# A change to a kernel

A Trainium2 kernel in Tile for eight cores. Each change is traced through the code before it is run; then its result is given, and at the end why.

## The inputs

From the reference program:

~~~python
kernel_name = 'mk_xattn_ffn_d1_seqx_r8_136057'
~~~

The reference program's inputs, by name, type and shape, before any split over the cores:

~~~text
x: bfloat16 [16, 128, 256]
ctx_1024: bfloat16 [16, 128, 128]
fside_BxSx2_0: bfloat16 [16, 128, 2]
L0_xattn_Wq: bfloat16 [256, 256]
L0_xattn_Wkv: bfloat16 [128, 512]
L0_xattn_Wout: bfloat16 [256, 256]
L0_xattn_bout: bfloat16 [256]
L0_ffn_W1: bfloat16 [1024, 256]
L0_ffn_b1: bfloat16 [1024]
L0_ffn_W2: bfloat16 [256, 1024]
L0_ffn_b2: bfloat16 [256]
L0_ffn_s_act1: bfloat16 [1]
L0_ffn_s_act2: bfloat16 [1]
~~~

## The kernel

This version passes the check below.

~~~python
import math
import concourse.bass as bass
from concourse import mybir
from concourse.libnrt import PhysicalAddress, get_dma_mask_from_physical, logical_to_physical_core_id
F32 = mybir.dt.float32
BF16 = mybir.dt.bfloat16
I32 = mybir.dt.int32
I16 = mybir.dt.int16
ALU = mybir.AluOpType
ACTF = mybir.ActivationFunctionType
AX = mybir.AxisListType
MAGIC = 1.5 * 2.0**23
NB = 2
CORES = ("core_a", "core_b", "hbm")
GROUPS = [list(range(8))]
SCALE = 1.0 / math.sqrt(8.0)
DEN_LO, DEN_HI = 1e-15, 1e15
def input_shard_spec():
    return {
        "x": (CORES, None, None),
        "ctx_1024": (CORES, None, None),
        "fside_BxSx2_0": (CORES, None, None),
        "L0_ffn_W1": (CORES, None),
        "L0_ffn_W2": (None, CORES),
    }
def kernel(tc, ins, outs):
    nc = tc.nc
    x, ctx, pos = ins["x"], ins["ctx_1024"], ins["fside_BxSx2_0"]
    Wq, Wkv, Wout, bout = (ins["L0_xattn_" + k] for k in ("Wq", "Wkv", "Wout", "bout"))
    W1, b1, W2, b2 = (ins["L0_ffn_" + k] for k in ("W1", "b1", "W2", "b2"))
    s1, s2 = ins["L0_ffn_s_act1"], ins["L0_ffn_s_act2"]
    out = outs[0]
    v, act, pool, pe = nc.vector, nc.scalar, nc.gpsimd, nc.tensor
    with (
        tc.tile_pool(name="sb", bufs=1) as sb,
        tc.tile_pool(name="work", bufs=2) as wk,
        tc.tile_pool(name="psl", bufs=1, space=bass.MemoryType.PSUM) as psl,
        tc.tile_pool(name="psm", bufs=1, space=bass.MemoryType.PSUM) as psm,
    ):
        def T(shape, dt, name):
            return sb.tile(shape, dt, name=name)
        lgn = [0]
        def lg_tile(shape, dt, name):
            lgn[0] += 1
            return psl.tile(shape, dt, name=f"{name}_{lgn[0]}", offset=4096 * (lgn[0] % 2))
        def mm_ps(shape, dt, name, bank="M"):
            if bank == "lg":
                return lg_tile(shape, dt, name)
            return psm.tile(shape, dt, name=name, tag="bank" + bank)
        x_sb = T([128, NB, 256], BF16, "x_sb")
        ctx_sb = T([128, NB, 128], BF16, "ctx_sb")
        pos_sb = T([128, NB, 2], BF16, "pos_sb")
        wq_sb = T([128, 2, 256], BF16, "wq_sb")
        wkv_sb = T([128, 512], BF16, "wkv_sb")
        wo_sb = T([128, 2, 256], BF16, "wo_sb")
        w12 = T([128, 2, 256], BF16, "w12")
        b1_sb = T([8, 128], BF16, "b1_sb")
        b2_sb = T([128, 256], BF16, "b2_sb")
        bo_sb = T([128, 256], BF16, "bo_sb")
        ss = T([128, 2], BF16, "ss")
        ident = T([128, 128], BF16, "ident")
        m16 = T([128, 4, 4], BF16, "m16")
        m4 = T([128, 4], BF16, "m4")
        mask = T([128, 4, 128], BF16, "mask")
        neg192 = T([128, 256], BF16, "neg192")
        neg128 = T([128, 128], BF16, "neg128")
        ones_row = T([2, 128], BF16, "ones_row")
        ones = T([128, 128], BF16, "ones")
        c3 = T([128, 256], BF16, "c3")
        c128 = T([128, 1], F32, "c128")
        c192 = T([128, 1], F32, "c192")
        magic = T([128, 2], F32, "magic")
        mhalf = T([128, 1], F32, "mhalf")
        s24 = T([24, 3, 8], BF16, "s24")
        s8 = T([24, 8], BF16, "s8")
        sel = T([24, 8, 128], BF16, "sel")
        vaug = T([128, NB, 32, 9], BF16, "vaug")
        avs, avt = {}, {}
        def av_bank(b, bank, bank3=None):
            n = 24 if bank3 else 32
            av = mm_ps([128, n, 9], F32, f"av{b}", bank)
            avs[b] = [av[:, 8 * i:8 * i + 8] for i in range(n // 8)]
            avt[b] = [(0, n, av)]
        def av_bank3(b, bank):
            av = mm_ps([128, 8, 9], F32, f"avl{b}", bank)
            avs[b].append(av)
            avt[b].append((24, 32, av))
        def av_of(b, lo, hi):
            for a, z, tl in avt[b]:
                if a <= lo and hi <= z:
                    return tl[:, lo - a:hi - a]
        def constants():
            v.memset(neg192[:], -192.0)
            v.memset(neg128[:], -128.0)
            pool.memset(ident[:], 1.0)
            pool.affine_select(out=ident[:], in_=ident[:], pattern=[[-1, 128]], base=0,
                               channel_multiplier=1, compare_op=ALU.is_equal, fill=0.0)
            v.memset(m16[:], 1.0)
            pool.affine_select(out=m16[:], in_=m16[:], pattern=[[-32, 4], [-8, 4]], base=0,
                               channel_multiplier=1, compare_op=ALU.is_ge, fill=0.0)
            pool.affine_select(out=m16[:], in_=m16[:], pattern=[[32, 4], [8, 4]], base=7,
                               channel_multiplier=-1, compare_op=ALU.is_ge, fill=0.0)
            v.memset(ones_row[:], 1.0)
            v.memset(c128[:], 128.0)
            v.memset(c192[:], 192.0)
            v.memset(magic[:, 0:1], MAGIC)
            v.memset(magic[:, 1:2], -MAGIC)
            v.memset(mhalf[:], -0.5)
            v.memset(vaug[:, :, :, 8:9], 1.0)
            v.memset(s24[:], 1.0)
            pool.affine_select(out=s24[:], in_=s24[:], pattern=[[-8, 3], [-1, 8]], base=0,
                               channel_multiplier=1, compare_op=ALU.is_equal, fill=0.0)
            v.tensor_reduce(out=m4[:], in_=m16[:].rearrange("p g j -> p j g"), axis=AX.X, op=ALU.max)
            pool.tensor_copy(mask[:], m4[:].unsqueeze(2).to_broadcast([128, 4, 128]))
            v.tensor_reduce(out=s8[:], in_=s24[:].rearrange("p i t -> p t i"), axis=AX.X, op=ALU.max)
        def dm(n, bank="M"):
            warm(n, mm_ps([128, 256], F32, "dm", bank)[:])
        def dmlg(n):
            warm(n, lg_tile([128, 256], F32, "dml")[:])
        def warm(n, dst):
            for _ in range(n):
                pe.matmul(dst, lhsT=neg128[:], rhs=neg192[:], start=True, stop=True)
        ang = T([128, NB, 2, 2, 2, 2], F32, "ang")
        angk = T([128, NB, 2, 8], F32, "angk")
        sck = T([128, NB, 2, 16, 8], BF16, "sck")
        scq = T([128, NB, 2, 16, 8], BF16, "scq")
        def angles():
            pos_bc = pos_sb[:].unsqueeze(3).to_broadcast([128, NB, 2, 2])
            for c in range(2):
                for f in range(2):
                    v.tensor_scalar(out=ang[:, :, c, :, f], in0=pos_bc, scalar1=(1.0, 0.01)[f] / (2 * math.pi),
                                    scalar2=(0.25, 0.0)[c], op0=ALU.mult, op1=ALU.add)
            angv = ang[:].rearrange("n b c p f s -> n b c (p f s)")
            v.tensor_scalar(out=angk[:], in0=angv, scalar1=MAGIC, scalar2=-MAGIC, op0=ALU.add, op1=ALU.add)
            v.tensor_tensor(out=angk[:], in0=angv, in1=angk[:], op=ALU.subtract)
            for b in range(NB):
                act.activation(sck[:, b], angk[:, b].unsqueeze(2).to_broadcast([128, 2, 16, 8]), ACTF.Sin, scale=2 * math.pi)
        def scale_tables(eng, b):
            eng.tensor_scalar(out=scq[:, b], in0=sck[:, b], scalar1=rstd[:, b:b + 1], scalar2=None, op0=ALU.mult)
        xn = T([128, NB, 256], BF16, "xn")
        mv = T([128, NB, 2], F32, "mv")
        rstd = T([128, NB], F32, "rstd")
        sts = T([128, NB, 6], F32, "sts")
        def ln1_aggr(b):
            v.bn_aggr(mv[:, b], sts[:, b])
        def ln1_rstd(b):
            v.tensor_scalar(out=rstd[:, b:b + 1], in0=mv[:, b, 1:2], scalar1=1e-5, scalar2=None, op0=ALU.add)
            pool.tensor_tensor(out=rstd[:, b:b + 1], in0=rstd[:, b:b + 1], in1=mhalf[:], op=ALU.pow)
        def ln1(b):
            ln1_aggr(b)
            ln1_rstd(b)
        def center(eng, b):
            eng.tensor_scalar(out=xn[:, b], in0=x_sb[:, b], scalar1=mv[:, b, 0:1], scalar2=None, op0=ALU.subtract)
        tabs = T([128, NB, 2, 2, 128], BF16, "tabs")
        xT = T([128, NB, 2, 128], BF16, "xT")
        cT = T([128, NB, 128], BF16, "cT")
        kblk = T([128, NB, 2, 4, 128], BF16, "kblk")
        qprod = T([128, NB, 2, 2, 128], BF16, "qprod")
        kprod = T([128, NB, 2, 2, 128], BF16, "kprod")
        kr = T([128, NB, 2, 128], BF16, "kr")
        wks = T([128, 256], BF16, "wks")
        wqs = T([128, 512], BF16, "wqs")
        wq_flat = wq_sb[:].rearrange("p k m -> p (k m)")
        def swap(eng, dst, src, s):
            d = dst.rearrange("p (m s) -> p m s", s=2)[:, :, s:s + 1]
            o = src.rearrange("p (m s) -> p m s", s=2)[:, :, 1 - s:2 - s]
            if s == 0:
                eng.tensor_scalar(out=d, in0=o, scalar1=-1.0, scalar2=None, op0=ALU.mult)
            else:
                eng.tensor_copy(d, o)
        def tables(b, which, bank="M"):
            tps = mm_ps([128, len(which), 2, 128], BF16, f"tabps{b}{which[0]}", bank)
            for n, i in enumerate(which):
                for c in range(2):
                    pe.transpose(tps[:, n, c], (scq, sck)[i][:, b, c].rearrange("n r d -> n (r d)"), ident[:])
            return tps
        def k_tables(bank):
            tps = mm_ps([128, NB, 2, 128], BF16, "ktabps", bank)
            for b in range(NB):
                for c in range(2):
                    pe.transpose(tps[:, b, c], sck[:, b, c].rearrange("n r d -> n (r d)"), ident[:])
            return tps
        def x_transpose(b, bank="M"):
            xtp = mm_ps([128, 2, 128], BF16, f"xtp{b}", bank)
            for k in range(2):
                pe.transpose(xtp[:, k], xn[:, b, k * 128:(k + 1) * 128], ident[:])
            return xtp
        def k_proj(ps, b, t):
            for s in range(2):
                pe.matmul(ps[:, s], lhsT=(wkv_sb, wks)[s][:, t * 128:(t + 1) * 128], rhs=cT[:, b], start=True, stop=True)
        def q_proj(ps, b, t):
            for s in range(2):
                for k in range(2):
                    w = wq_flat if s == 0 else wqs[:]
                    pe.matmul(ps[:, s], lhsT=w[:, k * 256 + t * 128:k * 256 + (t + 1) * 128], rhs=xT[:, b, k],
                              start=(k == 0), stop=(k == 1))
        def rot(dst, ps, b, i, t, tab=None):
            v.tensor_tensor(out=dst[:, b, t], in0=ps, in1=tabs[:, b, i] if tab is None else tab, op=ALU.mult)
        def rot2(dst, ps, b, i):
            v.tensor_tensor(out=dst[:, b], in0=ps, in1=tabs[:, b, i].unsqueeze(1).to_broadcast([128, 2, 2, 128]), op=ALU.mult)
        qr = T([128, NB, 2, 128], BF16, "qr")
        def q_add(b, t0, t1):
            v.tensor_tensor(out=qr[:, b, t0:t1], in0=qprod[:, b, t0:t1, 0], in1=qprod[:, b, t0:t1, 1], op=ALU.add)
        def k_add(b, t0, t1, eng=v):
            eng.tensor_tensor(out=kr[:, b, t0:t1], in0=kprod[:, b, t0:t1, 0], in1=kprod[:, b, t0:t1, 1], op=ALU.add)
        def k_mask(eng, b, t0, t1):
            n = t1 - t0
            eng.tensor_tensor(out=kblk[:, b, t0:t1], in0=kr[:, b, t0:t1].unsqueeze(2).to_broadcast([128, n, 4, 128]),
                              in1=mask[:].unsqueeze(1).to_broadcast([128, n, 4, 128]), op=ALU.mult)
        def v_proj(b, bank="M"):
            vps = mm_ps([128, 256], F32, f"vps{b}", bank)
            pe.matmul(vps[:], lhsT=cT[:, b], rhs=wkv_sb[:, 256:512], start=True, stop=True)
            return vps
        def v_copy(eng, b, vps):
            (eng.tensor_copy if eng is v else eng.copy)(vaug[:, b, :, 0:8], vps[:].rearrange("n (h e) -> n h e", e=8))
        mx = T([128, 2], BF16, "mx")
        mxall = T([128, 8, 2], BF16, "mxall")
        wpay = T([128, 512], BF16, "wpay")
        w1a = T([128, 8, 256], BF16, "w1a")
        w2a = T([128, 8, 256], BF16, "w2a")
        sf = T([128, 2], F32, "sf")
        rsf = T([128, 2], F32, "rsf")
        s1sq = T([128, 2], F32, "s1sq")
        sw = T([128, 2], F32, "sw")
        inv = T([128, 2], F32, "inv")
        sc = T([128, 2], F32, "sc")
        isc = T([128, 2], F32, "isc")
        cc = T([128, 1], F32, "cc")
        b2i = T([128, 256], I32, "b2i")
        b1f = T([128, 8], F32, "b1f")
        b1i = T([128, 8], I32, "b1i")
        b1p = T([128, 3, 8], BF16, "b1p")
        b1T = T([24, 128], BF16, "b1T")
        def bcast(dst, src, stream):
            with tc.collective(replica_groups=GROUPS, shared_outs=[dst], sems=1, stream=stream) as c:
                (recv,) = c.sems
                c.remote_dma_broadcast_einops(dst, src, remote_sem=recv, repeat="R p f -> S p R f")
                c.wait_inc(recv, 16, acquire=[dst])
        opened = {}
        def open_coll(stream, dsts, sems):
            opened[stream] = tc.collective(replica_groups=GROUPS, shared_outs=dsts, sems=sems, stream=stream)
            return opened[stream].__enter__()
        def close_coll(stream):
            opened.pop(stream).__exit__(None, None, None)
        def open_mx():
            opened["c_mx"] = open_coll("mx", [mxall[:]], 1)
        def send_mx():
            c = opened.pop("c_mx")
            c.remote_dma_broadcast_einops(mxall[:], mx[:], remote_sem=c.sems[0], repeat="R p f -> S p R f")
            c.wait_inc(c.sems[0], 16, acquire=[mxall[:]])
            close_coll("mx")
        def open_w():
            opened["c_w"] = open_coll("w", [w1a[:], w2a[:]], 2)
        def absmax_w(i, eng=v):
            eng.tensor_reduce(out=mx[:, i:i + 1], in_=w12[:, i], axis=AX.X, op=ALU.max, apply_absolute_value=True)
        def scales_pre():
            pool.tensor_copy(sf[:], ss[:])
            pool.memset(ones[:], 1.0 / 128.0)
            pool.memset(c3[:], 3.0 / 256.0)
            pool.tensor_tensor(out=s1sq[:, 0:1], in0=sf[:, 0:1], in1=sf[:, 0:1], op=ALU.mult)
            pool.tensor_scalar(out=s1sq[:, 1:2], in0=s1sq[:, 0:1], scalar1=1e-5, scalar2=None, op0=ALU.mult)
        def scales_pre2():
            v.reciprocal(rsf[:], sf[:])
        wi = T([128, 2, 256], BF16, "wi")
        mx2 = T([128, 2], BF16, "mx2")
        m1 = T([2, 1], F32, "m1")
        md = T([2, 2], BF16, "md")
        def scale_a(bank="X"):
            v.tensor_reduce(out=mx2[:], in_=mxall[:].rearrange("p r w -> p w r"), axis=AX.X, op=ALU.max)
            mt = mm_ps([2, 128], BF16, "mt", bank)
            pe.transpose(mt[:], mx2[:], ident[:])
            return mt
        def scale_m1(mt):
            v.tensor_reduce(out=m1[:], in_=mt[:], axis=AX.X, op=ALU.max)
        def scale_md():
            v.tensor_scalar(out=md[:], in0=ident[0:2, 0:2], scalar1=m1[:], scalar2=None, op0=ALU.mult)
        def scale_b2(bank="X"):
            mbc = mm_ps([128, 2], F32, "mbc", bank)
            pe.matmul(mbc[:], lhsT=ones_row[:], rhs=md[:], start=True, stop=True)
            return mbc
        def scale_sw(mbc):
            v.tensor_scalar(out=sw[:], in0=mbc[:], scalar1=1.0 / 7.0, scalar2=None, op0=ALU.mult)
        def scale_inv():
            v.reciprocal(inv[:], sw[:])
            scales_sc()
        def quant():
            for i in range(2):
                v.tensor_scalar(out=wi[:, i], in0=w12[:, i], scalar1=inv[:, i:i + 1], scalar2=192.0, op0=ALU.mult, op1=ALU.add)
        def w_transpose(bank="X"):
            wps = mm_ps([128, 4, 128], BF16, "wps", bank)
            for i in range(2):
                for k in range(2):
                    pe.transpose(wps[:, 2 * i + k], wi[:, i, k * 128:(k + 1) * 128], ident[:])
            return wps
        def send_w(wps):
            v.tensor_scalar(out=wpay[:], in0=wps[:].rearrange("p i f -> p (i f)"), scalar1=-192.0, scalar2=None, op0=ALU.add)
            c = opened.pop("c_w")
            for n, wa in enumerate((w1a, w2a)):
                c.remote_dma_broadcast_einops(wa[:], wpay[:, n * 256:(n + 1) * 256], remote_sem=c.sems[n], repeat="R p f -> S p R f")
            for n, wa in enumerate((w1a, w2a)):
                c.wait_inc(c.sems[n], 16, acquire=[wa[:]])
            close_coll("w")
        def scales_sc():
            v.tensor_tensor(out=sc[:], in0=sf[:], in1=sw[:], op=ALU.mult)
        def scales_isc():
            v.reciprocal(isc[:], sc[:])
            v.tensor_tensor(out=cc[:], in0=sc[:, 0:1], in1=rsf[:, 1:2], op=ALU.mult)
        def b1_tr(bank="M"):
            b1t = mm_ps([128, 8], BF16, "b1t", bank)
            pe.transpose(b1t[:], b1_sb[:], ident[0:8, 0:8])
            return b1t
        def b1_cp(b1t):
            v.tensor_copy(b1f[:], b1t[:])
        def b1_steps(eng):
            def to_int():
                eng.tensor_scalar(out=b1i[:], in0=b1f[:], scalar1=isc[:, 0:1], scalar2=None, op0=ALU.mult)
            def to_float():
                eng.tensor_copy(b1f[:], b1i[:])
            def part(i):
                return lambda: eng.tensor_copy(b1p[:, i], b1f[:])
            def rest(i):
                return lambda: eng.tensor_tensor(out=b1f[:], in0=b1f[:], in1=b1p[:, i], op=ALU.subtract)
            return [to_int, to_float, part(0), rest(0), part(1), rest(1), part(2)]
        def b1_rows_t(bank="M"):
            ps = mm_ps([24, 128], BF16, "b1Tp", bank)
            pe.transpose(ps[:], b1p[:].rearrange("p i t -> p (i t)"), ident[:])
            return ps
        def b1_rows_c(ps):
            act.copy(b1T[:], ps[:])
        def b2_int(eng):
            eng.tensor_scalar(out=b2i[:], in0=b2_sb[:], scalar1=isc[:, 1:2], scalar2=None, op0=ALU.mult)
        parts = ((0, 1, 3), (0, 4, 4), (1, 1, 3), (1, 4, 4))
        every = [T([128, n, 256], BF16, f"every{b}{lo}") for b, lo, n in parts]
        all8 = T([128, 8, 256], BF16, "all8")
        fl2 = T([128, 2], BF16, "fl2")
        flall = T([128, 8, 2], BF16, "flall")
        at = T([128, NB, 32, 8], BF16, "at")
        rden = T([128, NB, 32], F32, "rden")
        atT = T([128, NB, 2, 128], BF16, "atT")
        wTs = [T([128, 8, 128], BF16, f"wT{i}") for i in range(8)]
        def norm_r(b, lo, hi):
            v.reciprocal(rden[:, b, lo:hi], av_of(b, lo, hi)[:, :, 8])
        def norm_m(b, lo, hi):
            v.tensor_tensor(out=at[:, b, lo:hi], in0=av_of(b, lo, hi)[:, :, 0:8],
                            in1=rden[:, b, lo:hi].unsqueeze(2).to_broadcast([128, hi - lo, 8]), op=ALU.mult)
        def norm(b, lo, hi):
            norm_r(b, lo, hi)
            norm_m(b, lo, hi)
        def at_transpose(b, t, bank="M"):
            ps = mm_ps([128, 128], BF16, "atT_ps", bank)
            pe.transpose(ps[:], at[:, b, 16 * t:16 * t + 16].rearrange("p h e -> p (h e)"), ident[:])
            return ps
        def at_transpose2(b, bank="M"):
            ps = mm_ps([128, 2, 128], BF16, "atT2_ps", bank)
            for t in range(2):
                pe.transpose(ps[:, t], at[:, b, 16 * t:16 * t + 16].rearrange("p h e -> p (h e)"), ident[:])
            return ps
        def at_copy2(b, ps):
            v.tensor_copy(atT[:, b], ps[:])
        def at_copy(b, t, ps):
            v.tensor_copy(atT[:, b, t], ps[:])
        split_q = set()
        def logits(b, gg, nwarm=0):
            lg = lg_tile([128, 2, 4, 128], F32, "lg")
            warm(nwarm, lg[:, 0, 0:2])
            for j in range(4):
                for g2 in range(2):
                    g = gg * 2 + g2
                    t, r = g // 4, g % 4
                    terms = [qprod[32 * r:32 * r + 32, b, t, s] for s in range(2)] if (b, t) in split_q else [qr[32 * r:32 * r + 32, b, t]]
                    for n, rhs in enumerate(terms):
                        pe.matmul(lg[:, g2, j], lhsT=kblk[32 * r:32 * r + 32, b, t, j], rhs=rhs,
                                  start=(n == 0), stop=(n == len(terms) - 1))
            return lg
        def expw(b, gg, lg):
            act.activation(wTs[4 * b + gg][:], lg[:].rearrange("p a j q -> p (a j) q"), ACTF.Exp, scale=SCALE)
        def av_mm(b, gg):
            for h8 in range(8):
                h = gg * 8 + h8
                pe.matmul(avs[b][gg][:, h8], lhsT=wTs[4 * b + gg][:, h8], rhs=vaug[:, b, h], start=True, stop=True)
        def attn_safe(b):
            av_bank(b, "P")
            for g in range(8):
                t, r = g // 4, g % 4
                lg = lg_tile([128, 4, 128], F32, "lgs")
                terms = [qprod[32 * r:32 * r + 32, b, t, s] for s in range(2)] if (b, t) in split_q else [qr[32 * r:32 * r + 32, b, t]]
                for n, lhsT in enumerate(terms):
                    pe.matmul(lg[:], lhsT=lhsT, rhs=kblk[32 * r:32 * r + 32, b, t], start=(n == 0), stop=(n == len(terms) - 1))
                mrow = wk.tile([128, 4], F32, name="mrow")
                v.tensor_reduce(out=mrow[:], in_=lg[:], axis=AX.X, op=ALU.max)
                ls = wk.tile([128, 4, 128], F32, name="ls")
                v.tensor_tensor(out=ls[:], in0=lg[:], in1=mrow[:].unsqueeze(2).to_broadcast([128, 4, 128]), op=ALU.subtract)
                wr = wk.tile([128, 4, 128], BF16, name="wr")
                act.activation(wr[:], ls[:], ACTF.Exp, scale=SCALE)
                wtp = mm_ps([128, 4, 128], BF16, "wtp")
                for j in range(4):
                    pe.transpose(wtp[:, j], wr[:, j], ident[:])
                wT = wk.tile([128, 4, 128], BF16, name="wTs")
                v.tensor_copy(wT[:], wtp[:])
                for j in range(4):
                    h = g * 4 + j
                    pe.matmul(av_of(b, h, h + 1)[:, 0], lhsT=wT[:, j], rhs=vaug[:, b, h], start=True, stop=True)
            norm(b, 0, 32)
            for t in range(2):
                at_copy(b, t, at_transpose(b, t))
        class S:
            pass
        def new_q():
            q = S()
            q.hq = {}
            return q
        def flag(b, q=None):
            q = q or new_q()
            rc = wk.tile([128, 32], F32, name="rc")
            pool.tensor_scalar(out=rc[:], in0=rden[:, b], scalar1=1.0 / DEN_HI, scalar2=1.0 / DEN_LO, op0=ALU.max, op1=ALU.min)
            pool.tensor_tensor(out=rc[:], in0=rc[:], in1=rden[:, b], op=ALU.subtract)
            q.rc = rc
            return q
        def flag2(q, b):
            v.tensor_reduce(out=fl2[:, b:b + 1], in_=q.rc[:], axis=AX.X, op=ALU.max, apply_absolute_value=True)
        def out_proj_pre(q, b, bank="X"):
            q.x2p = mm_ps([128, 256], F32, f"x2p{b}", bank)[:]
            pe.matmul(q.x2p, lhsT=ident[:], rhs=x_sb[:, b], start=True, stop=False)
            pe.matmul(q.x2p, lhsT=ones[:], rhs=bo_sb[:], start=False, stop=False)
        def out_proj_a(q, b):
            pe.matmul(q.x2p, lhsT=atT[:, b, 0], rhs=wo_sb[:, 0], start=False, stop=False)
        def out_proj_b(q, b):
            pe.matmul(q.x2p, lhsT=atT[:, b, 1], rhs=wo_sb[:, 1], start=False, stop=True)
        def ln2_st(q):
            q.st = wk.tile([128, 6], F32, name="st")
            v.bn_stats(q.st[:], q.x2p)
        def ln2_ag(q):
            q.mv2 = wk.tile([128, 2], F32, name="mv2")
            v.bn_aggr(q.mv2[:], q.st[:])
        def ln2_stats(q, b):
            ln2_st(q)
            ln2_ag(q)
        def ln2_rs_pool_a(q):
            q.rs = wk.tile([128, 1], F32, name="rs")
            v.tensor_scalar(out=q.rs[:], in0=q.mv2[:, 1:2], scalar1=s1sq[:, 0:1], scalar2=s1sq[:, 1:2], op0=ALU.mult, op1=ALU.add)
        def ln2_rs_pool_b(q):
            pool.tensor_tensor(out=q.rs[:], in0=q.rs[:], in1=mhalf[:], op=ALU.pow)
        def ln2_rs(q):
            mv2 = q.mv2
            rs = q.rs = wk.tile([128, 1], F32, name="rs")
            act.activation(rs[:], mv2[:, 1:2], ACTF.Ln, scale=s1sq[:, 0:1], bias=s1sq[:, 1:2])
            act.activation(rs[:], rs[:], ACTF.Exp, scale=-0.5)
        def ln2_center(q):
            q.xc = wk.tile([128, 256], F32, name="xc")
            v.tensor_scalar(out=q.xc[:], in0=q.x2p, scalar1=q.mv2[:, 0:1], scalar2=None, op0=ALU.subtract)
        def ln2_quant(q):
            q.xq = wk.tile([128, 256], BF16, name="xq")
            v.tensor_scalar(out=q.xq[:], in0=q.xc[:], scalar1=q.rs[:], scalar2=192.0, op0=ALU.mult, op1=ALU.add)
        def resid(q):
            q.x2b = wk.tile([128, 256], F32, name="x2b")
            v.scalar_tensor_tensor(out=q.x2b[:], in0=b2i[:], scalar=sc[:, 1:2], in1=q.x2p, op0=ALU.mult, op1=ALU.add)
        hpn = [0]
        def hp_bias(q, halves=(0, 1)):
            if not hasattr(q, "hp"):
                q.hp = []
            for hh in halves:
                hp = psl.tile([128, 4, 128], F32, name=f"hp{hpn[0]}", offset=(2048, 6144, 4096, 0)[hpn[0] % 4])
                hpn[0] += 1
                pe.matmul(hp[:], lhsT=b1T[:], rhs=sel[:, 4 * hh:4 * hh + 4], start=True, stop=False)
                q.hp.append(hp)
        def xq_transpose(q, bank="M"):
            ps = mm_ps([128, 2, 128], F32, "xqT_ps", bank)
            pe.matmul(ps[:], lhsT=neg128[:], rhs=c3[:], start=True, stop=False)
            for k in range(2):
                pe.matmul(ps[:, k], lhsT=q.xq[:, k * 128:(k + 1) * 128], rhs=ident[:], start=False, stop=(k == 1))
            q.xqps = ps
        def xq_clip(q):
            q.xqT = wk.tile([128, 2, 128], BF16, name="xqT")
            v.tensor_scalar(out=q.xqT[:], in0=q.xqps[:], scalar1=-8.0, scalar2=7.0, op0=ALU.max, op1=ALU.min)
        def ffn1(q, hh):
            for t4 in range(4):
                for k in range(2):
                    pe.matmul(q.hp[hh][:, t4], lhsT=w1a[:, 4 * hh + t4, k * 128:(k + 1) * 128], rhs=q.xqT[:, k], start=False,
                              stop=(t4 == 3 and k == 1))
        def evac(q, t0, t1, eng):
            hp = q.hp[t0 // 4][:, t0 % 4:t0 % 4 + t1 - t0]
            hq = q.hq[t0] = wk.tile([128, t1 - t0, 128], I16, name=f"hq{t0}{t1}")
            if eng is act:
                act.activation(hq[:], hp, ACTF.Relu, scale=cc[:])
            else:
                v.tensor_scalar(out=hq[:], in0=hp, scalar1=cc[:], scalar2=0.0, op0=ALU.mult, op1=ALU.max)
        def clip(q, t0, lo, hi):
            if not hasattr(q, "hc"):
                q.hc = wk.tile([128, 8, 128], BF16, name="hc")
            v.tensor_scalar(out=q.hc[:, lo:hi], in0=q.hq[t0][:, lo - t0:hi - t0], scalar1=15.0, scalar2=None, op0=ALU.min)
        def ffn2_start(q, bank="Q"):
            q.op = mm_ps([128, 256], F32, "op", bank)
        def ffn2(q, ts, first=False, last=False):
            for n, t in enumerate(ts):
                pe.matmul(q.op[:], lhsT=q.hc[:, t], rhs=w2a[:, t], start=(first and n == 0), stop=(last and n == len(ts) - 1))
        def mine(q):
            q.mine = wk.tile([128, 256], BF16, name="mine")
            v.scalar_tensor_tensor(out=q.mine[:], in0=q.op[:], scalar=sc[:, 1:2], in1=q.x2b[:], op0=ALU.mult, op1=ALU.add)
        def store(b, lo, src):
            n = src.shape[1]
            nc.sync.dma_start(out=out.rearrange("(r b) n d -> n r b d", b=NB)[:, lo:lo + n, b], in_=src)
        final = {}
        def open_final():
            final["cm"] = tc.collective(replica_groups=GROUPS, shared_outs=[flall[:]] + [e[:] for e in every], sems=5, stream="fin")
            final["c"] = final["cm"].__enter__()
        def close_final():
            final["cm"].__exit__(None, None, None)
        def send_flags():
            c = final["c"]
            c.remote_dma_broadcast_einops(flall[:], fl2[:], remote_sem=c.sems[4], repeat="R p f -> S p R f")
            c.wait_inc(c.sems[4], 16, acquire=[flall[:]])
        def send(qs):
            c = final["c"]
            for arm in tc.SwitchCoreId([mybir.EngineType.Pool, mybir.EngineType.SP]):
                base = arm.logical - arm.logical % 8
                phys = [logical_to_physical_core_id(base + r, arm.node_id_4) for r in range(8)]
                masks = [get_dma_mask_from_physical(p, phys[0]) for p in phys]
                me = arm.logical % 8
                own = [0, 1]
                pa = PhysicalAddress.from_phys(phys[0], node_id=arm.node_id_4)
                if me != 0:
                    for i, (b, lo, n) in enumerate(parts):
                        if lo <= me < lo + n:
                            c.remote_dma(every[i][:, me - lo], qs[b].mine[:], remote_sem=c.sems[i],
                                         pid=pa.pnc, routing_id=pa.rid, dma_engine_mask=masks[me])
                    continue
                for i in (None, 0, None, 1, 2, 3):
                    if i is None:
                        b = own.pop(0)
                        store(b, 0, qs[b].mine[:].unsqueeze(1))
                        continue
                    b, lo, n = parts[i]
                    c.wait_inc(c.sems[i], sum(bin(m).count("1") for m in masks[lo:lo + n]), acquire=[every[i][:]])
                    store(b, lo, every[i][:])
        def finish(b):
            q = new_q()
            out_proj_pre(q, b)
            out_proj_a(q, b)
            out_proj_b(q, b)
            ln2_stats(q, b)
            ln2_center(q)
            ln2_rs(q)
            resid(q)
            ln2_quant(q)
            hp_bias(q)
            xq_transpose(q)
            xq_clip(q)
            for hh in range(2):
                ffn1(q, hh)
            for hh in range(2):
                evac(q, 4 * hh, 4 * hh + 4, act)
                clip(q, 4 * hh, 4 * hh, 4 * hh + 4)
            ffn2_start(q)
            ffn2(q, range(8), True, True)
            mine(q)
            bcast(all8[:], q.mine[:], f"b{b}")
            store(b, 0, all8[:])
        fl = T([128, 8], BF16, "fl")
        fb = T([128, 1], BF16, "fb")
        fi = T([1, 1], I32, "fi")
        def flags_or():
            v.tensor_tensor(out=fl[:], in0=flall[:, :, 0], in1=flall[:, :, 1], op=ALU.max)
            v.tensor_scalar(out=fl[:], in0=fl[:], scalar1=0.0, scalar2=None, op0=ALU.not_equal)
            v.tensor_reduce(out=fb[:], in_=fl[:], axis=AX.X, op=ALU.max)
        def flags_t(bank="M"):
            ftp = mm_ps([1, 128], BF16, "ftp", bank)
            pe.transpose(ftp[:], fb[:], ident[:])
            return ftp
        def flags_i(ftp):
            v.tensor_reduce(out=fi[:], in_=ftp[:], axis=AX.X, op=ALU.max)
        with tc.manual_schedule():
            nc.sync.dma_start(out=pos_sb[:], in_=pos.rearrange("b n d -> n b d"))
            nc.sync.dma_start(out=x_sb[:], in_=x.rearrange("b n d -> n b d"))
            nc.sync.dma_start(out=ctx_sb[:], in_=ctx.rearrange("b n d -> n b d"))
            nc.sync.dma_start(out=wkv_sb[:], in_=Wkv[:, :])
            nc.sync.dma_start(out=wq_sb[:], in_=Wq.rearrange("(k p) m -> p k m", p=128))
            nc.sync.dma_start(out=w12[:, 0], in_=W1[:, :])
            nc.sync.dma_start(out=w12[:, 1].rearrange("p (r f) -> p r f", r=2), in_=W2.rearrange("(r p) f -> p r f", p=128))
            nc.sync.dma_start(out=ss[:, 0:1], in_=s1[:].partition_broadcast(128))
            nc.sync.dma_start(out=ss[:, 1:2], in_=s2[:].partition_broadcast(128))
            nc.sync.dma_start(out=wo_sb[:], in_=Wout.rearrange("(k p) m -> p k m", p=128))
            nc.sync.dma_start(out=bo_sb[:], in_=bout[:].partition_broadcast(128))
            nc.sync.dma_start(out=b1_sb[:], in_=b1[:].rearrange("(t p) -> t p", t=8))
            nc.sync.dma_start(out=b2_sb[:], in_=b2[:].partition_broadcast(128))
            constants()
            w0 = lg_tile([128, 256], F32, "w0")
            warm(11, w0[:])
            angles()
            v.bn_stats(sts[:, 0], x_sb[:, 0])
            ln1(0)
            center(v, 0)
            ctp = mm_ps([128, NB, 128], BF16, "ctp")
            for b in range(NB):
                pe.transpose(ctp[:, b], ctx_sb[:, b], ident[:])
            act.copy(cT[:], ctp[:])
            tk = k_tables("X")
            act.copy(tabs[:, :, 1], tk[:])
            swap(v, wks[:], wkv_sb[:, 0:256], 0)
            swap(v, wks[:], wkv_sb[:, 0:256], 1)
            xtp = x_transpose(0, "P")
            act.copy(xT[:, 0], xtp[:])
            act.preload_act_table_set("natural_log_exp_and_others")
            swap(v, wqs[:], wq_flat, 0)
            swap(pool, wqs[:], wq_flat, 1)
            k0a = mm_ps([128, 2, 128], F32, "k0a", "Q")
            k_proj(k0a, 0, 0)
            scale_tables(v, 0)
            warm(1, w0[:])
            tq0 = tables(0, [0])
            absmax_w(0)
            q0a = lg_tile([128, 2, 128], F32, "q0a")
            q_proj(q0a, 0, 0)
            k0b = mm_ps([128, 2, 128], F32, "k0b", "X")
            k_proj(k0b, 0, 1)
            q0b = mm_ps([128, 2, 128], F32, "q0b", "P")
            q_proj(q0b, 0, 1)
            rot(kprod, k0a[:], 0, 1, 0)
            v.tensor_copy(tabs[:, 0, 0], tq0[:, 0])
            k_add(0, 0, 1)
            rot(qprod, q0a[:], 0, 0, 0)
            vps = v_proj(0, "Q")
            q_add(0, 0, 1)
            k_mask(v, 0, 0, 1)
            raw = {}
            for nm, ps in (("k0b", k0b), ("q0b", q0b)):
                raw[nm] = T([128, 2, 128], BF16, "raw_" + nm)
                act.copy(raw[nm][:], ps[:])
            v_copy(act, 0, vps)
            scales_pre()
            v.bn_stats(sts[:, 1], x_sb[:, 1])
            open_mx()
            lg0 = logits(0, 0, 3)
            expw(0, 0, lg0)
            b1t = b1_tr()
            k1a = mm_ps([128, 2, 128], F32, "k1a", "X")
            k_proj(k1a, 1, 0)
            rot(kprod, raw["k0b"][:], 0, 1, 1)
            ln1_aggr(1)
            rot(qprod, raw["q0b"][:], 0, 0, 1)
            ln1_rstd(1)
            k_add(0, 1, 2)
            center(v, 1)
            q_add(0, 1, 2)
            b1_cp(b1t)
            k_mask(v, 0, 1, 2)
            lg1 = logits(0, 1)
            expw(0, 1, lg1)
            k1b = mm_ps([128, 2, 128], F32, "k1b", "P")
            k_proj(k1b, 1, 1)
            xtp = x_transpose(1)
            scale_tables(v, 1)
            v.tensor_copy(xT[:, 1], xtp[:])
            lg2 = logits(0, 2)
            expw(0, 2, lg2)
            tq1 = tables(1, [0])
            q1 = [mm_ps([128, 2, 128], F32, f"q1{t}", "QX"[t]) for t in range(2)]
            q_proj(q1[0], 1, 0)
            rot(kprod, k1a[:], 1, 1, 0)
            k_add(1, 0, 1, pool)
            absmax_w(1)
            send_mx()
            open_w()
            lg3 = logits(0, 3)
            expw(0, 3, lg3)
            q_proj(q1[1], 1, 1)
            dm(4, "M")
            v.tensor_copy(tabs[:, 1, 0], tq1[:, 0])
            rot(qprod, q1[0][:], 1, 0, 0)
            q_add(1, 0, 1)
            k_mask(v, 1, 0, 1)
            scales_pre2()
            rot(kprod, k1b[:], 1, 1, 1)
            av_bank(0, "M")
            av_mm(0, 0)
            av_mm(0, 1)
            lg4 = logits(1, 0)
            expw(1, 0, lg4)
            lg5 = logits(1, 1)
            expw(1, 1, lg5)
            av_mm(0, 2)
            k_add(1, 1, 2)
            k_mask(pool, 1, 1, 2)
            pool.tensor_copy(sel[:], s8[:].unsqueeze(2).to_broadcast([24, 8, 128]))
            rot(qprod, q1[1][:], 1, 0, 1)
            mt = scale_a()
            vps = v_proj(1, "P")
            av_mm(0, 3)
            q_add(1, 1, 2)
            dm(3, "Q")
            scale_m1(mt)
            scale_md()
            q0 = new_q()
            q1_ = new_q()
            norm_r(0, 0, 32)
            v_copy(v, 1, vps)
            lg6 = logits(1, 2)
            expw(1, 2, lg6)
            mbc = scale_b2()
            scale_sw(mbc)
            norm_m(0, 0, 32)
            scale_inv()
            lg7 = logits(1, 3)
            expw(1, 3, lg7)
            quant()
            out_proj_pre(q0, 0, "P")
            a0 = at_transpose2(0, "M")
            scales_isc()
            b1s = b1_steps(pool)
            for f in b1s[:3]:
                f()
            at_copy2(0, a0)
            av_bank(1, "Q", "M")
            av_mm(1, 0)
            av_mm(1, 1)
            wps = w_transpose("X")
            out_proj_a(q0, 0)
            out_proj_b(q0, 0)
            b2_int(v)
            send_w(wps)
            av_mm(1, 2)
            dm(1, "M")
            ln2_st(q0)
            av_bank3(1, "lg")
            av_mm(1, 3)
            norm_r(1, 0, 24)
            norm_r(1, 24, 32)
            ln2_ag(q0)
            ln2_rs(q0)
            norm_m(1, 0, 24)
            norm_m(1, 24, 32)
            out_proj_pre(q1_, 1, "X")
            dm(3, "M")
            for f in b1s[3:]:
                f()
            open_final()
            ln2_center(q0)
            a0 = at_transpose2(1, "lg")
            b1t = b1_rows_t("Q")
            b1_rows_c(b1t)
            dm(2, "M")
            at_copy2(1, a0)
            ln2_quant(q0)
            out_proj_a(q1_, 1)
            out_proj_b(q1_, 1)
            resid(q0)
            xq_transpose(q0, "M")
            hp_bias(q0)
            ln2_st(q1_)
            ln2_ag(q1_)
            ln2_rs(q1_)
            xq_clip(q0)
            ln2_center(q1_)
            hp_bias(q1_)
            flag(0, q0)
            flag(1, q1_)
            ffn1(q0, 0)
            ln2_quant(q1_)
            xq_transpose(q1_, "Q")
            ffn1(q0, 1)
            evac(q0, 0, 4, act)
            xq_clip(q1_)
            clip(q0, 0, 0, 4)
            evac(q0, 4, 8, act)
            resid(q1_)
            flag2(q0, 0)
            flag2(q1_, 1)
            send_flags()
            ffn1(q1_, 0)
            clip(q0, 4, 4, 8)
            ffn1(q1_, 1)
            evac(q1_, 0, 4, act)
            ffn2_start(q0, "M")
            ffn2(q0, range(0, 8), True, True)
            clip(q1_, 0, 0, 4)
            evac(q1_, 4, 8, act)
            flags_or()
            clip(q1_, 4, 4, 8)
            mine(q0)
            ffn2_start(q1_, "Q")
            ffn2(q1_, range(0, 8), True, True)
            ftp = flags_t()
            mine(q1_)
            flags_i(ftp)
            send([q0, q1_])
            close_final()
        rv = nc.values_load(fi[:], min_val=0, max_val=1)
        with tc.If(rv > 0):
            for b in range(NB):
                attn_safe(b)
                finish(b)
~~~

## The check

Each version is built for the chip and then run in the instruction-level simulator with its race detector on. The run must end, and the outputs must be finite and agree with the reference within bounds. A version can fail by a data race, a semaphore race, a deadlock, NaN or inf, wrong values, a read of memory that it has not written, or a refusal by the build. The simulator fills memory that was never written with NaN and refuses most reads of bytes that still belong to an earlier tile. Tile gives a tile its slot at its first write; tiles of one tag take their slots in the order in which the code first writes them, while other ready work may be reordered; a deadlock over slots is found when the kernel is built.

## Change 1, to the kernel above

~~~diff
--- before.py
+++ after.py
@@ -641,7 +641,6 @@
             k_add(0, 1, 2)
             center(v, 1)
             q_add(0, 1, 2)
-            b1_cp(b1t)
             k_mask(v, 0, 1, 2)
             lg1 = logits(0, 1)
             expw(0, 1, lg1)
@@ -663,21 +662,21 @@
             lg3 = logits(0, 3)
             expw(0, 3, lg3)
             q_proj(q1[1], 1, 1)
-            dm(4, "M")
+            av_bank(0, "M")
+            av_mm(0, 0)
+            av_mm(0, 1)
             v.tensor_copy(tabs[:, 1, 0], tq1[:, 0])
+            scales_pre2()
+            b1_cp(b1t)
             rot(qprod, q1[0][:], 1, 0, 0)
             q_add(1, 0, 1)
             k_mask(v, 1, 0, 1)
-            scales_pre2()
             rot(kprod, k1b[:], 1, 1, 1)
-            av_bank(0, "M")
-            av_mm(0, 0)
-            av_mm(0, 1)
             lg4 = logits(1, 0)
             expw(1, 0, lg4)
+            av_mm(0, 2)
             lg5 = logits(1, 1)
             expw(1, 1, lg5)
-            av_mm(0, 2)
             k_add(1, 1, 2)
             k_mask(pool, 1, 1, 2)
             pool.tensor_copy(sel[:], s8[:].unsqueeze(2).to_broadcast([24, 8, 128]))
~~~

### Trace

1. Hunks in order.
 - First: `b1_cp(b1t)` leaves its place between `q_add(0, 1, 2)` and `k_mask(v, 0, 1, 2)`. It touches PSUM tile `b1t` (tag `bankM`) and SBUF `b1f`.
 - Second: `dm(4, "M")` goes. `av_bank(0, "M")`, `av_mm(0, 0)` and `av_mm(0, 1)` move up ahead of the `tabs` copy (tag `bankM`, `wTs[0]`, `wTs[1]`, `vaug`). `scales_pre2()` moves up (`sf`, `rsf`). `b1_cp(b1t)` lands after it. `av_mm(0, 2)` moves ahead of `lg5`.

2. Order of `bankM` tiles. Pool `psm` has `bufs=1` and the tag is `"bank" + bank`, so one slot serves all. First writes around the change: `tq0`, `b1t` (by `b1_tr()`), `xtp` of `x_transpose(1)`, `tq1`, then formerly `dm`, then `av0`. Now the order is `b1t`, `xtp`, `tq1`, `av0`. Each first write must wait until all accesses to the previous tile are done.

3. Does `av0` overtake the read of `tq1`? `av_mm(0, 0)` on TensorE writes `av0` in code before `v.tensor_copy(tabs[:, 1, 0], tq1[:, 0])` on VectorE. The removed `dm(4, "M")` stood in exactly this position relative to that copy. TensorE waits for the copy; the copy needs only the `tq1` transposes, which TensorE issued earlier. That wait alone has no return edge from TensorE.

4. Does `b1t` still get its reader in time? `b1t = b1_tr()` writes through `pe.transpose(b1t[:], b1_sb[:], ...)`. Its only reader is `v.tensor_copy(b1f[:], b1t[:])`, formerly ahead of `x_transpose(1)`. Now that read comes after `xtp`, `tq1` and `av0` have all been first written in code.
 - TensorE: `xtp = x_transpose(1)` needs the `bankM` slot, so it needs `b1t` released, so it needs `b1_cp`.
 - VectorE in code order: `k_mask(v, 0, 1, 2)`, `scale_tables(v, 1)`, `v.tensor_copy(xT[:, 1], xtp[:])`, ..., `scales_pre2()`, `b1_cp(b1t)`.
 - The `xT` copy needs the `xtp` transposes and sits ahead of `b1_cp` on the same engine. The Trainium skill gives the VectorE queue as strict FIFO, so `b1_cp` cannot pass a blocked copy.
 The loop is: `xtp` transposes wait for `b1_cp`, `b1_cp` waits behind the `xT` copy, the `xT` copy waits for the `xtp` transposes.

5. Could a reordering break that loop? `b1_cp` depends on nothing but `b1t` and could run early if VectorE work were free to move. The body is inside `with tc.manual_schedule():`, which points to the written order being the issue order; the implementation is not printed. In that order the cycle is closed. A second bank cannot rescue it, since the tag has one slot. The other VectorE users of the slot add edges of the same kind: `tabs[:, 1, 0]` from `tq1` also precedes `b1_cp`.

6. Is there a similar pattern in the unchanged part that shows it to be harmless? The only late read found is that of `tq1` behind `dm(4, "M")`, where the late reader has no VectorE predecessor that needs the new tile. Here a predecessor does, so the two cases differ.

7. Remaining moves.
 - `scales_pre2()` reads `sf`, written by `pool.tensor_copy(sf[:], ss[:])` in `scales_pre()`, earlier in code; `rsf` is first read in `scales_isc()`, later.
 - `av_mm(0, 0)` and `av_mm(0, 1)` read `wTs[0]` and `wTs[1]`, written by `expw(0, 0, lg0)` and `expw(0, 1, lg1)`. `vaug[:, 0]` comes from `v_copy(act, 0, vps)` and the ones column from `constants()`. All precede.
 - `av_mm(0, 2)` reads `wTs[2]` from `expw(0, 2, lg2)`; `avs[0]` is set by the moved `av_bank`. `lg5` uses its own offset in `psl`, untouched.
 - `b1f` is next read by `b1s[0]` after `scales_isc()`, still behind `b1_cp` in code.
 - Removing `dm(4, "M")` takes away warm-up results nobody reads.

8. Weighing. The moved reads and matmuls are otherwise covered by earlier writers. The late `b1_cp` closes a TensorE to VectorE cycle over the single `bankM` slot, certain whenever VectorE keeps written order. It involves no data values, and such a slot cycle is met at build time. The forecast is a deadlock, with a small chance that the scheduler lifts `b1_cp` ahead.

Verdict before the run: it deadlocks (chance of passing: 6 in 100).

### Result

The version deadlocked.

~~~text
concourse.bass_interp.DeadlockException: Deadlock detected!
Tile xtp1_357 (needed by I-358, InstMatmult from kernel.py::186) is waiting for a slot of tag 'bankM' of pool 'psm' (bufs=1); all of that tag's slots are held by b1t_330.
If the tiles on a line above must be live at the same time, raise bufs= for their tag or give some of them another tag.
Core 0, ins I-359, InstMatmult from kernel.py::186 deadlocked waiting for instruction I-358, InstMatmult from kernel.py::186 to start in instruction I-359
Core 0, ins I-361, InstTensorCopy from kernel.py::651 deadlocked waiting for instruction I-359, InstMatmult from kernel.py::186 to complete in instruction I-361
Core 0, ins I-361, InstTensorCopy from kernel.py::651 deadlocked waiting for instruction I-358, InstMatmult from kernel.py::186 to complete in instruction I-361
Core 0, ins I-363, InstMatmult from kernel.py::372 deadlocked waiting for instruction I-359, InstMatmult from kernel.py::186 to start in instruction I-363
Core 0, ins I-364, InstMatmult from kernel.py::372 deadlocked waiting for instruction I-363, InstMatmult from kernel.py::372 to start in instruction I-364
Core 0, ins I-365, InstMatmult from kernel.py::372 deadlocked waiting for instruction I-363, InstMatmult from kernel.py::372 to start in instruction I-365
Core 0, ins I-366, InstMatmult from kernel.py::372 deadlocked waiting for instruction I-364, InstMatmult from concourse/kernel
~~~

## Trying a fix

Step 4 found it: `xtp1_357`, first written by I-358, wants the one `bankM` slot that `b1t_330` holds. I-361 is the `xT` copy at line 651, ahead of the late `b1_cp(b1t)` on VectorE. The message is cut after I-366. `b1_cp` must precede that copy.

~~~diff
--- before.py
+++ after.py
@@ -647,4 +647,5 @@
             k1b = mm_ps([128, 2, 128], F32, "k1b", "P")
             k_proj(k1b, 1, 1)
+            b1_cp(b1t)
             xtp = x_transpose(1)
             scale_tables(v, 1)
@@ -668,5 +669,4 @@
             v.tensor_copy(tabs[:, 1, 0], tq1[:, 0])
             scales_pre2()
-            b1_cp(b1t)
             rot(qprod, q1[0][:], 1, 0, 0)
             q_add(1, 0, 1)
~~~

`b1_cp` stays behind `k_mask(v, 0, 1, 2)`, as the change wanted, but now needs only the earlier `b1t` transpose, so `xtp` gets its slot. The `bankM` order is then `b1t`, `xtp`, `tq1`, `av0`. The early `av_mm(0, 0)` waits for the `tabs` copy, whose inputs TensorE has already issued. The `psl` offsets keep their alternation. A hidden fault among the moved matmuls is the small remaining risk. Chance of passing: 94 in 100.

The patched version passed the check.

The run confirms that the slot cycle is gone and that the moved matmuls pass; the patched version was not run on a chip. The patch cures the fault for the check and gives up the late place of `b1_cp`. "must precede that copy" holds only while `b1_tr()` keeps its place: moving it below `tables(1, [0])` is an untried alternative.

## Why change 1 failed

The deciding rule is that a tile's first write waits while an unreleased tile holds its tag's last slot, and the release needs every access to the holder. The wait and the holder are in the message, and the single slot is also in `bufs=1` in the code; that a release needs every access is how Tile frees a slot. Before the change, `b1_cp(b1t)` stood ahead of `x_transpose(1)` and of the copy out of `xtp`, so VectorE could always release the slot.

On a chip. The build stops while the instructions are being ordered, so no program exists and nothing reaches a chip.

The trace in hindsight. The forecast was right, and step 4 decided it. Step 5 rested on an inference about `manual_schedule()`, whose body is left out; the result settles that doubt, since `b1_cp` was not moved up. Step 4's strict FIFO citation describes the engine queue at run time, while this stop came during ordering, so written order is what carried the argument. Step 3's finding that `av0` behind `tq1` makes no cycle, and step 7's moved reads and matmuls, agree with the patched version, which keeps all of those moves except the late `b1_cp`.

To carry over. When a tile's last read is moved in a manually ordered kernel with a one-slot tag, list the later tiles of that tag and check that the read still comes, on its engine, before any instruction that needs one of them, directly or through another engine.
